# A change to a kernel

A Trainium2 kernel in raw Bass. Each change is traced through the code before it is run; then its result is given, and at the end why.

## The inputs

From the reference program:

~~~python
kernel_name = 'mk_flamingo_gated_d2_seqx_r4_fb84e5'
~~~

The reference program's inputs, by name, type and shape:

~~~text
x: float32 [16, 100, 512]
ctx_512: float32 [16, 361, 128]
g_xattn: float32 [2]
g_ffn: float32 [2]
L0_xattn_Wq: float32 [2048, 512]
L0_xattn_w_kc_q: float32 [16, 128, 384]
L0_xattn_w_kc_kv: float32 [16, 128, 128]
L0_xattn_W_qr: float32 [16, 384, 64]
L0_xattn_W_kr: float32 [16, 128, 64]
L0_xattn_Wo: float32 [512, 2048]
L0_ffn_w_gate: float32 [2048, 512]
L0_ffn_w_up: float32 [2048, 512]
L0_ffn_w_down: float32 [512, 2048]
L1_xattn_Wq: float32 [512, 512]
L1_xattn_Wkv_expand: float32 [1024, 128]
L1_xattn_Wout: float32 [512, 512]
L1_ffn_Wr: float32 [512, 7]
L1_ffn_br: float32 [7]
L1_ffn_gate_bias: float32 [7]
L1_ffn_Wup: float32 [7, 512, 512]
L1_ffn_bup: float32 [7, 512]
L1_ffn_Wgate: float32 [7, 512, 512]
L1_ffn_bgate: float32 [7, 512]
L1_ffn_Wdown: float32 [7, 512, 512]
L1_ffn_bdown: float32 [7, 512]
L1_ffn_Wsu: float32 [512, 512]
L1_ffn_bsu: float32 [512]
L1_ffn_Wsg: float32 [512, 512]
L1_ffn_bsg: float32 [512]
L1_ffn_Wsd: float32 [512, 512]
L1_ffn_bsd: float32 [512]
~~~

## The kernel

This version passes the check below. Parts that the changes do not touch are left out, as marked.

~~~python
from contextlib import ExitStack
import concourse.bass as bass
from concourse import mybir
from concourse.alu_op_type import AluOpType as ALU
F32 = mybir.dt.float32
F32R = mybir.dt.float32r
BF16 = mybir.dt.bfloat16
I32 = mybir.dt.int32
ACT = mybir.ActivationFunctionType
AX = mybir.AxisListType
B, S, D = 16, 100, 512
L, DC = 361, 128
LE = L + L % 2
KC = D // 128
EPS = 1e-5
H0, DK, CQ, R = 16, 128, 384, 64
PAIRS = H0 // 2
CB = CQ // 128
LC, LCN = 121, 3
HB = B // 2
HT = HB * S
NT = 400
GB = NT // S
# ... lines 24 to 29 left out
class Core:
    def __init__(self, nc, ctx):
        self.nc, self.ctx, self.stage_sems = nc, ctx, []
        self.x_all = self.sbuf("residual", [128, B, D])
# ... lines 34 to 36 left out
        self.eps = self.sbuf("eps", [128, 1])
        self.gates = self.sbuf("tanh_gates", [128, 4])
        self.mv_all = self.sbuf("mean_var", [128, B, 2])
        self.rstd_all = self.sbuf("rstd", [128, B])
        self.nmr_all = self.sbuf("minus_mean_rstd", [128, B])
        self.stats_all = self.sbuf("bn_stats", [128, B, 6])
        self.std_all = self.sbuf("std", [128, B])
        self.mv, self.rstd, self.nmr, self.stats, self.std = (
            a[0:S] for a in (self.mv_all, self.rstd_all, self.nmr_all, self.stats_all, self.std_all))
        self.wscale, self.winv = self.sbuf("ffn_w_scale", [128, 3]), self.sbuf("ffn_w_inverse", [128, 3])
        self.packed = (range(0, HT // 128), range(HT // 128, PT))
        self.tile_out = [nc.alloc_semaphore(f"x_tile_stored{t}") for t in range(PT)]
# ... lines 49 to 52 left out
    def load_rows(self, sp, x_next, b):
        sp.wait_ge(self.tile_out[min(b, PT - 1)], 16)
        sp.dma_start(self.x[:, b, :], x_next[b * S:(b + 1) * S, :]).then_inc(self.rows_in[b // GB], 16)
    def spin(self, pe, bank, count):
        for _ in range(count):
            pe.matmul(self.ps[:, bank, 0:128], self.ident[:], self.ident[:], start=True, stop=True)
    def sem(self, name):
        s = self.nc.alloc_semaphore(name)
        self.stage_sems.append(s)
        return s
# ... lines 63 to 66 left out
class NormSems:
    def __init__(self, core, tag):
        self.bn = core.sem(tag + "_bn")
        self.var = core.sem(tag + "_var")
        self.std = core.sem(tag + "_std")
        self.rstd = core.sem(tag + "_rstd")
def norm_stats_dve(dve, core, s, tiles):
    for t in tiles:
        dve.bn_stats(core.stats[:, t, :], core.x[:, t, :]).then_inc(s.bn, 1)
    for k, t in enumerate(tiles):
        dve.wait_ge(s.bn, k + 1)
        dve.bn_aggr(core.mv[:, t, :], core.stats[:, t, :]).then_inc(s.var, 1)
    norm_rstd_dve(dve, core, s.std, s.rstd, tiles)
def norm_rstd_dve(dve, core, std, rstd, tiles, earlier=0, all_rows=False):
    lo, hi = tiles.start, tiles.stop
    dve.wait_ge(std, earlier + 1)
    rows = slice(0, 128 if all_rows else S)
    mean, v, y = core.mv_all[rows, lo:hi, 0], core.mv_all[rows, lo:hi, 1], core.rstd_all[rows, lo:hi]
    tmp, m = core.std_all[rows, lo:hi], core.nmr_all[rows, lo:hi]
    steps = [
        lambda: dve.reciprocal(y, tmp),
        lambda: dve.tensor_tensor(tmp, y, y, ALU.mult),
        lambda: dve.scalar_tensor_tensor(out=tmp, in0=v, scalar=EPS, in1=tmp, op0=ALU.add, op1=ALU.mult),
        lambda: dve.tensor_scalar(tmp, tmp, -0.5, 1.5, ALU.mult, ALU.add),
        lambda: dve.tensor_tensor(y, y, tmp, ALU.mult),
        lambda: dve.scalar_tensor_tensor(out=m, in0=mean, scalar=-1.0, in1=y,
                                         op0=ALU.mult, op1=ALU.mult),
    ]
# ... lines 95 to 100 stand in the diff
                   ACT.Sqrt, bias=core.eps[0:S, 0:1]).then_inc(s.std, 1)
def latent_attention(core, x_in, x_rows, ctx_in, g_x, g_f, w_pack, rope_q, rope_k, w_ffn, w_quant):
    nc, ps = core.nc, core.ps
    tag = "la_"
    RUNS = 2 * PAIRS
    with ExitStack() as own:
        def sb(name, shape, dt=F32):
            return core.sbuf(tag + name, shape, dt, own)
        def sem(name):
            return core.sem(tag + name)
# ... lines 111 to 136 left out
        FIRST_SUM, EACH_SUM, FIRST_SIGN, EACH_SIGN = 1, 6, PAIRS + 1, 5
        raw_all = wts[1][:, 0:HB * LCN * DC].rearrange("p (b c d) -> p b c d", b=HB, c=LCN)
        CUTS = (3 * 128, 3 * 128 - HT % 128)
        RUN = 2 * CB * NT
        XN_AT = 4 * (HT - CUTS[1])
# ... lines 142 to 145 left out
        xn = [flat[0:S, i * RUN + XN_AT:i * RUN + XN_AT + D] for i in range(2)]
# ... lines 147 to 153 stand in the diff
        w_first, w_in = sem("first_weights_in"), [sem(f"weights_in{i}") for i in range(2)]
# ... lines 155 to 179 left out
        TILES0 = HT // 128
# ... lines 181 to 194 left out
        def chunks_of(n, again):
            first, each = (FIRST_SIGN, EACH_SIGN) if again else (FIRST_SUM, EACH_SUM)
# ... lines 197 to 209 left out
        def outs_at(n):
            lo = 13 if ends_half(n) else 15
# ... lines 212 to 219 left out
        def ctx_of(n, run, low):
            lo, hi = tokens_of(n, run)
            each = 2 * (hi - lo)
            return ctx_all[:, run, low * each:(low + 1) * each].rearrange("p (h s) -> p h s", h=2)
        def pieces(n, b):
            for run in range(2):
                lo, hi = (max(a, c) for a, c in zip(tokens_of(n, run), (b * S, 0)))
                hi = min(hi, (b + 1) * S)
# ... lines 228 to 233 left out
        def delta(n, run, k):
            lo, hi = (v + n // PAIRS * HT for v in tokens_of(n, run))
# ... lines 236 to 266 left out
        with nc.Block() as block:
            @block.sync
            def _(sp):
                sp.dma_start(core.x_all[:, 0:GB, :], x_in[:, 0:GB, :]).then_inc(x_loaded[0], 16)
                sp.dma_start(wts[0][:, 0:W_R], w_pack[0, :, 0:W_R]).then_inc(w_first, 16)
                sp.dma_start(core.x_all[:, GB:HB, :], x_in[:, GB:HB, :]).then_inc(x_loaded[1], 16)
# ... lines 273 to 278 left out
                def load_chunk(c):
                    m, lo, width = chunks[c]
# ... lines 281 to 293 left out
                def refill_signs(n, which):
                    for c in chunks_of(n, True)[which]:
                        m, lo, width = chunks[c]
# ... lines 297 to 332 left out
            def _(pool):
# ... lines 334 to 657 left out
            def _(act):
                def norm(t):
                    if t % HB >= 2:
                        act.wait_ge(x_t, t - 1)
                    act.activation(xn[t % 2], core.x[:, t, :], ACT.Identity, bias=core.nmr[:, t:t + 1],
                                   scale=core.rstd[:, t:t + 1]).then_inc(normed, 1)
# ... lines 664 to 688 left out
                def std(part):
                    ts = slice(PARTS[part].start, PARTS[part].stop)
                    act.wait_ge(x_var, PARTS[part].stop)
                    act.activation(core.std[:, ts], core.mv[:, ts, 1], ACT.Sqrt,
                                   bias=core.eps[0:S, 0:1]).then_inc(x_std, 1)
                def chunk(n, k):
                    for again in (False, True):
# ... lines 696 to 698 left out
                        m, lo, width = chunks[c]
# ... lines 700 to 707 left out
                def pair(n):
# ... lines 709 to 735 left out
                    for s in slots(n):
                        if s < ITEMS:
# ... lines 738 to 740 left out
                            act.activation(prob[:, s % 4, 0:L], ps[0:S, s % 2, 0:L], ACT.Exp,
                                           bias=nmax[:, s % 4:s % 4 + 1],
# ... lines 743 to 808 left out
            def _(dve):
                def stats(t):
# ... lines 811 to 828 left out
                def rope(n, u, c):
# ... lines 830 to 835 left out
                    if starts_half(n) and k == 0:
                        dve.wait_ge(x_t, n // PAIRS * HB + HB)
# ... lines 838 to 896 left out
                def pair(n):
# ... lines 898 to 915 left out
                    if n == RUNS - 1:
                        for t in core.packed[0]:
                            dve.wait_ge(x_bn, B + t + 1)
                            dve.bn_aggr(core.mv_all[:, t, :], core.stats_all[:, t, :]).then_inc(x_var, 1)
# ... lines 920 to 935 left out
                    qk_low(n, 0, 1)
# ... lines 937 to 943 stand in the diff
                                              negate=True).then_inc(s_max, 1)
# ... lines 945 to 969 left out
                        if s == TILE_AT + 2 and tile_of(n) is not None:
                            t = tile_of(n)
                            dve.wait_ge(f_add, t + 1)
                            dve.bn_stats(core.stats_all[:, t, :], core.x_all[:, t, :]).then_inc(x_bn, 1)
# ... lines 974 to 1024 left out
PT = -(-B * S // 128)
FIRST = 4
def rows_of_tile(t):
    return min(128, B * S - t * 128)
def quantised_ffn(core, w_quant, x_next, shared, w_att, ctx_in):
# ... lines 1030 to 1032 left out
    with ExitStack() as own:
        def sb(name, shape, dt=F32):
            return core.sbuf(tag + name, shape, dt, own)
        def sem(name):
            return core.sem(tag + name)
# ... lines 1038 to 1041 left out
        xmax, xscale, xinv = sb("x_max", [128, PT]), sb("x_scale", [128, PT]), sb("x_inverse", [128, PT])
        gscale, uscale = sb("gate_scale", [128, PT]), sb("up_scale", [128, PT])
# ... lines 1044 to 1047 left out
        XB = 3
        xn, xq = sb("xn", [128, XB, D]), sb("xn_quant", [128, 2, D], BF16)
        h = sb("hidden", [128, 2, DI])
        hq = sb("hidden_quant", [128, 2, DI], BF16)
# ... lines 1052 to 1059 stand in the diff
        g_psum, u_psum, g_out, u_out = sem("gate_psum"), sem("up_psum"), sem("gate_out"), sem("up_out")
        h_part = sem("h_part_absmax")
# ... lines 1062 to 1066 left out
        def psx(t):
            n = rows_of_tile(t)
# ... lines 1069 to 1073 left out
        with nc.Block() as block:
            @block.sync
            def _(sp):
# ... lines 1077 to 1080 left out
                for t in range(PT):
                    sp.wait_ge(o_add, t + 1)
                    n = rows_of_tile(t)
                    sp.dma_start(x_next[t * 128:t * 128 + n, :], core.x_all[0:n, t, :]).then_inc(core.tile_out[t], 16)
# ... lines 1085 to 1087 left out
            def _(pool):
                pool.memset(rnd[:], ROUND).then_inc(consts, 1)
# ... lines 1090 to 1096 stand in the diff
                                       core.nmr_all[0:n, t:t + 1], ALU.mult, ALU.add).then_inc(n_done, 1)
                for t in range(FIRST):
                    norm(t)
                for t in range(FIRST, PT):
                    n = rows_of_tile(t)
                    norm(t)
                    pool.wait_ge(n_inv, t + 1)
                    pool.tensor_scalar(xn[0:n, t % XB, :], xn[0:n, t % XB, :], xinv[0:n, t:t + 1], ROUND,
# ... lines 1105 to 1107 left out
            def _(pe):
                def turn_x(t):
# ... lines 1110 to 1119 left out
                    mm.then_inc(x_t, 1)
# ... lines 1121 to 1146 left out
                def narrow(t):
                    n = rows_of_tile(t)
# ... lines 1149 to 1152 left out
                    pe.wait_ge(x_done, min(PT, t + FIRST))
                    pe.wait_ge(t_out, t * 2 + 2)
                    for i in range(IC):
# ... lines 1156 to 1162 stand in the diff
                for t in range(PT):
                    widen(t, range(NC - 1))
                    if t:
                        turn(t - 1)
                        if t + FIRST - 1 < PT:
# ... lines 1168 to 1171 left out
                turn(PT - 1)
# ... lines 1173 to 1183 stand in the diff
                def widen(t, c):
                    n = rows_of_tile(t)
# ... lines 1186 to 1190 left out
                def turn(t):
                    n = rows_of_tile(t)
# ... lines 1193 to 1197 left out
                def scaled(t):
                    n, par = rows_of_tile(t), t % 2
# ... lines 1200 to 1207 stand in the diff
                    act.wait_ge(n_inv, t + 1)
                    act.activation(xn[0:n, t % XB, :], xn[0:n, t % XB, :], ACT.Identity, bias=rnd[0:n, 0:1],
# ... lines 1210 to 1216 stand in the diff
                    for c in range(NC - 1):
                        widen(t, c)
                    if t:
                        turn(t - 1)
                        if t + FIRST - 1 < PT:
# ... lines 1222 to 1224 left out
                turn(PT - 1)
            @block.vector
            def _(dve):
# ... lines 1228 to 1242 left out
                def x_quantise(t):
                    n = rows_of_tile(t)
                    dve.wait_ge(n_mul, t + 1)
                    if t >= 2:
                        dve.wait_ge(x_t, t - 1)
# ... lines 1248 to 1279 left out
                def add(t):
                    n = rows_of_tile(t)
                    dve.wait_ge(o_psum, t + 1)
                    x = core.x_all[0:n, t, :]
                    dve.scalar_tensor_tensor(out=x, in0=ps[0:n, 6 + t % 2, :], scalar=oscale[0:n, t % 2:t % 2 + 1],
                                             in1=x, op0=ALU.mult, op1=ALU.add).then_inc(o_add, 1)
                def batch_stats(g, half):
                    dve.wait_ge(core.rows_in[g], 16 * GB)
                    for b in range(2):
# ... lines 1289 to 1295 stand in the diff
                    x_scales(t)
# ... lines 1297 to 1311 stand in the diff
                        widen(t, c)
# ... lines 1313 to 1318 stand in the diff
                                    batch_stats(g, steps.index(t - 1))
                    h_scales(t)
                    if t + FIRST < PT:
# ... lines 1322 to 1327 stand in the diff
    return wa
# ... lines 1329 to 1357 left out
def causal_attention(core, wa, x_next):
    nc, ps = core.nc, core.ps
    tag = "ca_"
    with ExitStack() as own:
        def sb(name, shape, dt=F32):
            return core.sbuf(tag + name, shape, dt, own)
        def sem(name):
            return core.sem(tag + name)
        w, lat = wa.all, wa.lat[0:S]
        xn = sb("xn", [S, 2, D])
# ... lines 1368 to 1376 left out
        maskb, identb = sb("mask_bf16", [S, 2, S], BF16), sb("identity_bf16", [S, S], BF16)
# ... lines 1378 to 1384 stand in the diff
        v_psum, v_out = sem("v_psum"), sem("v_out")
# ... lines 1386 to 1389 left out
        o_psum, o_add, n_bn, late_bn = sem("out_psum"), sem("out_added"), sem("new_bn"), sem("late_bn")
        LATE, LATE_AT = B - GB, 4
        ITEMS = B * KC
# ... lines 1393 to 1398 stand in the diff
                 ("q", 1), ("k", 3), ("q", 2), ("v", 0), ("q", 3), ("v", 1), ("v", 2), ("v", 3)]
        NF = len(FRONT)
        def front_bank(k):
            return 6 + k % 2
        def score_banks(j):
            return slice(j % 2 * 2, j % 2 * 2 + 2)
# ... lines 1405 to 1412 left out
        def front_at(s):
            return (s // NF + 1, s % NF) if s < NF * (GROUPS - 1) else None
        with nc.Block() as block:
            @block.sync
            def _(sp):
                for b in (LATE + 1, LATE + 2, LATE, LATE + 3):
# ... lines 1419 to 1424 stand in the diff
                                   pattern=[[-1, S]], channel_multiplier=1).then_inc(mask_zero, 1)
                pool.memset(even[:], 0.0).then_inc(parity, 1)
                pool.wait_ge(parity, 1)
                for h in range(HPB):
                    pool.memset(even[h * HD:(h + 1) * HD, h % 2:h % 2 + 1], 1.0).then_inc(consts, 1)
                    pool.wait_ge(consts, 1 + h)
                pool.wait_ge(mask_zero, 2)
# ... lines 1432 to 1451 stand in the diff
                    if piece and FRONT[piece[1]][0] == "x":
                        t = piece[0] * GB + FRONT[piece[1]][1] + 2
                        if t < min(B, (piece[0] + 1) * GB + 2):
                            norm(t)
# ... lines 1456 to 1458 left out
            def _(pe):
                def front(g, k, n):
                    kind, i = FRONT[k]
                    bank = front_bank(n)
                    if n >= 2:
                        kind2, i2 = FRONT[(n - 2) % NF]
                        pe.wait_ge(*reader(kind2, (n - 2) // NF, i2))
                    if kind == "x":
                        t = g * GB + i
                        pe.wait_ge(normed, t + 1)
                        for c in range(KC):
                            mm = pe.transpose(ps[:, bank, c * S:(c + 1) * S], xn[:, t % 2, c * 128:(c + 1) * 128],
                                              core.ident[0:S, 0:S])
                        mm.then_inc(x_t, 1)
                    elif kind == "k":
                        pe.wait_ge(l_out, g + 1)
                        pe.matmul(ps[:, bank, 0:NT], w[:, A_K + i * 128:A_K + (i + 1) * 128],
                                  latt[:, g * GB:(g + 1) * GB, :].rearrange("p b s -> p (b s)"),
                                  start=True, stop=True).then_inc(k_psum, 1)
                    elif kind == "q":
                        pe.wait_ge(x_low, (g + 1) * GB)
                        for c in range(KC):
                            for j, (a, x) in enumerate(((wa.qh, xth), (wa.qh, xtl), (wa.ql, xth))):
                                mm = pe.matmul(ps[:, bank, 0:NT], a[:, c, i * 128:(i + 1) * 128], x[:, c, :],
                                               start=(c == 0 and j == 0), stop=(c == KC - 1 and j == 2))
                        mm.then_inc(q_psum, 1)
                    else:
                        pe.matmul(ps[0:S, bank, :], latt[:, g * GB + i, :], w[:, A_V:A_ALL],
                                  start=True, stop=True).then_inc(v_psum, 1)
# ... lines 1488 to 1523 left out
                def out(b):
                    pe.wait_ge(m_low, b + 1)
                    for c in range(KC):
                        for k, (a, m) in enumerate(((oh, wa.oh), (oh, wa.ol), (ol, wa.oh))):
# ... lines 1528 to 1530 left out
                for g in range(GROUPS):
# ... lines 1532 to 1538 stand in the diff
                pe.wait_ge(l_out, GROUPS)
                for s in range(SLOTS):
# ... lines 1541 to 1547 left out
                    if piece:
                        front(piece[0], piece[1], NF + s)
# ... lines 1550 to 1552 left out
            def _(act):
                def front(g, k, n):
                    kind, i = FRONT[k]
                    bank = front_bank(n)
                    if kind == "x":
                        t = g * GB + i
                        act.wait_ge(x_t, t + 1)
                        if g:
                            act.wait_ge(q_psum, g * KC)
                        act.copy(xth[:, :, i * S:(i + 1) * S],
                                 ps[:, bank, 0:KC * S].rearrange("p (c s) -> p c s", c=KC)).then_inc(x_high, 1)
                    elif kind == "k":
                        act.wait_ge(k_psum, g * KC + i + 1)
                        if g >= 2:
                            act.wait_ge(s_psum, (g - 1) * GB * KC)
                        for h in range(2):
                            act.activation(kt[:, g % 2, i, :, h, :],
                                           ps[:, bank, 0:NT].rearrange("p (b s) -> p b s", b=GB), ACT.Copy,
                                           scale=even[:, h:h + 1]).then_inc(k_out, 1)
                    elif kind == "q":
                        act.wait_ge(q_psum, g * KC + i + 1)
                        if g >= 2:
                            act.wait_ge(s_psum, (g - 1) * GB * KC)
                        act.activation(qt[:, g % 2, i, :], ps[:, bank, 0:NT], ACT.Copy,
                                       scale=float(HD) ** -0.5).then_inc(q_out, 1)
                    else:
                        b = g * GB + i
                        act.wait_ge(v_psum, b + 1)
                        if b >= VR:
                            act.wait_ge(m_psum, b - VR + 1)
                        act.copy(v[:, b % VR, :], ps[0:S, bank, :]).then_inc(v_out, 1)
# ... lines 1584 to 1592 left out
                def high(b):
                    act.wait_ge(m_psum, b + 1)
                    if b >= 2:
# ... lines 1596 to 1606 stand in the diff
                    act.copy(latt[:, g * GB:(g + 1) * GB, :].rearrange("p b s -> p (b s)"),
                             ps[:, g, 0:NT]).then_inc(l_out, 1)
                for k in range(NF):
                    front(0, k, k)
                for s in range(SLOTS):
                    piece = front_at(s - 1) if s else None
                    if piece:
                        front(piece[0], piece[1], NF + s - 1)
                    if 0 <= s - TURN_AT < ITEMS:
# ... lines 1616 to 1623 stand in the diff
            def _(dve):
                def front(g, k, n):
                    kind, i = FRONT[k]
                    bank = front_bank(n)
                    if kind == "x":
                        dve.wait_ge(x_high, g * GB + i + 1)
                        dve.tensor_tensor(xtl[:, :, i * S:(i + 1) * S],
                                          ps[:, bank, 0:KC * S].rearrange("p (c s) -> p c s", c=KC),
                                          xth[:, :, i * S:(i + 1) * S].bitcast(F32), ALU.subtract).then_inc(x_low, 1)
# ... lines 1633 to 1661 left out
                def stats(t):
# ... lines 1663 to 1680 stand in the diff
                        stats(LATE + s - LATE_AT)
                    if s == LATE_AT + GB:
                        dve.wait_ge(late_bn, 2 * GB)
# ... lines 1684 to 1690 stand in the diff
                    if piece:
                        front(piece[0], piece[1], NF + s - 1)
# ... lines 1693 to 1696 left out
                    if s >= STATS_AT and (s - STATS_AT) % KC == 0:
# ... lines 1698 to 1703 stand in the diff
UP, GATE, DOWN = range(MATS)
BT = 128
BN = 2 * BT
N_TOK = B * S
ROWS = N_TOK + BT
# ... lines 1709 to 1711 left out
NP = (RT - E) // 2
NS = RT - 2 * NP
RB = NP + NS
# ... lines 1715 to 1717 left out
OWN = 6
XR = OWN + 2 * KC
# ... lines 1720 to 1747 left out
    return next(j for j in range(SH, BLOCKS) if is_pair(j) and version_of(j) == v)
# ... lines 1749 to 1752 left out
def expert_ffn(core, w_exp, b_exp, b_down, w_router, b_router, order, tokens, out):
    nc, ps = core.nc, core.ps
    tag = "ex_"
    rows = nc.dram_tensor("normed_rows", (ROWS, D), F32).ap()
    table = nc.dram_tensor("slot_table", (BT * RT, 2), I32).ap()
    with ExitStack() as own:
        def sb(name, shape, dt=F32):
            return core.sbuf(tag + name, shape, dt, own)
        def sem(name):
            return core.sem(tag + name)
        raw = sb("raw_weights", [128, MATS, KC * D])
        wh, wl = sb("weights_high", [128, MATS, KC * D], F32R), sb("weights_low", [128, MATS, KC * D], F32R)
        xn_own = sb("xn", [S, OWN, D])
# ... lines 1766 to 1780 left out
        bias, bsel = sb("biases", [128, EA, 2 * KC]), sb("block_biases", [128, RB + 1, 2 * KC])
# ... lines 1782 to 1789 left out
        one, two, hit = sb("first", [S, B, E]), sb("second", [S, B, E]), sb("hit", [S, B, E])
        both, earlier = sb("chosen", [S, B, E]), sb("earlier_in_tile", [S, B, E])
        top = sb("top", [S, B])
        before, ones = sb("before", [S, S]), sb("ones", [S, 128])
        count, upto = sb("count", [128, E, B]), sb("count_upto", [128, E, B])
        restart = sb("restart", [128, E, B])
        tiles, pairs, odd = sb("tiles", [128, E]), sb("pairs", [128, E]), sb("odd_tile", [128, E])
# ... lines 1797 to 1806 left out
        ns = NormSems(core, tag)
# ... lines 1808 to 1811 left out
        small_in, consts, tri_one = sem("small_in"), sem("consts"), sem("before_one")
        bias_zero, bias_split, pg_zero, pg_split = sem("bias_zero"), sem("bias_split"), sem("probs_zero"), sem("probs_split")
        normed = [sem("normed_even"), sem("normed_odd")]
        x_t, x_out = sem("x_transposed"), [sem("x_t_out_even"), sem("x_t_out_odd")]
        x_routed, lt_out, lg_done = sem("x_routed"), sem("logits_t_out"), sem("logits_done")
        rows_out = [sem(f"rows_out{k}") for k in range(XR)]
# ... lines 1818 to 1854 left out
        def xn(t):
            k = t % XR
            if k < OWN:
                return xn_own[:, k, :]
            m, k = divmod(k - OWN, KC)
            return raw[0:S, GATE + m, k * D:(k + 1) * D]
# ... lines 1861 to 1871 left out
        with nc.Block() as block:
            @block.sync
            def _(sp):
# ... lines 1875 to 1879 left out
                def rows_of(j):
                    n = tiles_of(j)
                    last = min(B - 1, (BN * j + BT * n - 1) // S)
# ... lines 1883 to 1899 left out
                for t in range(B):
                    sp.wait_ge(normed[t % 2], t // 2 + 1)
                    sp.dma_start(rows[t * S:(t + 1) * S, :], xn(t)).then_inc(rows_out[t % XR], 16)
# ... lines 1903 to 1908 left out
                sp.wait_ge(consts, 2)
                sp.dma_start(rows[N_TOK:ROWS, :], zero[:]).then_inc(rows_pad, 16)
# ... lines 1911 to 1946 left out
            def _(act):
# ... lines 1948 to 1958 left out
                def row_norm(t):
                    if t >= XR:
                        act.wait_ge(rows_out[t % XR], 16 * (t // XR))
                        act.wait_ge(x_t, t - XR + 1)
                    act.activation(xn(t), core.x[:, t, :], ACT.Identity, bias=core.nmr[:, t:t + 1],
                                   scale=core.rstd[:, t:t + 1]).then_inc(normed[1], 1)
                def turned(t):
                    g = t // GB
                    act.wait_ge(x_t, t + 1)
# ... lines 1968 to 1980 left out
                def up_high(j):
                    n = width(j)
                    act.wait_ge(bias_ready, 1 if j < SH else 2)
                    for c in range(KC):
                        act.wait_ge(u_psum, j * KC + c + 1)
                        dst = uh if is_pair(j) else us
                        act.activation(dst[:, c, :], upb(j, c, n), ACT.Identity, bias=bias_of(j, UP, c)).then_inc(u_high, 1)
                        if c == 1 and (j == 0 or new_weights(j)):
                            high(version_of(j), GATE)
                def gate(j):
                    n = width(j)
                    for c in range(KC + 1):
                        if c < KC:
# ... lines 1994 to 1996 left out
                            act.activation(sg[:, c % 2, 0:n], gateb(c, n), ACT.Silu, bias=bias_of(j, GATE, c)).then_inc(g_silu, 1)
# ... lines 1998 to 2008 left out
                def first_out(j):
                    tile = first_tile(j)
# ... lines 2011 to 2022 stand in the diff
                        logits(t // GB - 1)
# ... lines 2024 to 2048 left out
            def _(dve):
                done = [0]
                def step(ins):
                    done[0] += 1
                    ins.then_inc(step_done, 1)
                    dve.wait_ge(step_done, done[0])
# ... lines 2055 to 2249 left out
                def own():
                    blocks_e = [128, RB, E]
                    at, last = seq[:, E + NP:E + RB], odd_end[:, E - 1:E]
# ... lines 2253 to 2281 left out
                    dve.tensor_scalar(owner[:], owner[:], float(E - 1), None, ALU.min).then_inc(owners, 1)
# ... lines 2283 to 2289 left out
                def choose_biases():
                    blocks_e = [128, RB, E]
                    for k in range(2 * KC):
                        step(dve.tensor_tensor(past[:], mine[:], bias[:, 0:E, k].unsqueeze(1).to_broadcast(blocks_e), ALU.mult))
# ... lines 2294 to 2299 left out
                def turned(t):
                    g = t // GB
                    dve.wait_ge(x_t, t + 1)
                    if g >= 2:
# ... lines 2304 to 2314 stand in the diff
                dve.wait_ge(small_in, 80)
                dve.wait_ge(bd_in, 48)
                dve.tensor_copy(bsel[:, 0, :], bias[:, E, :]).then_inc(bias_ready, 1)
# ... lines 2318 to 2321 left out
                dve.wait_ge(consts, 6)
# ... lines 2323 to 2328 left out
                for j in range(BLOCKS):
                    if j == SH:
                        dve.wait_ge(tab_in, 16)
                    work, steps = {0: (placing, 4), 1: (owning, 2), 2: (owning, 2),
# ... lines 2333 to 2350 left out
                    if j + 2 < BLOCKS:
# ... lines 2352 to 2370 stand in the diff
                pool.memset(before[:], 1.0).then_inc(tri_one, 1)
                pool.wait_ge(tri_one, 2)
                pool.affine_select(out=before[:], in_=before[:], compare_op=ALU.is_gt, fill=0.0, base=0,
                                   pattern=[[1, S]], channel_multiplier=-1).then_inc(consts, 1)
                pool.memset(restart[:], 1.0).then_inc(tri_one, 1)
                pool.wait_ge(tri_one, 3)
                pool.memset(restart[:, :, 0:1], 0.0).then_inc(consts, 1)
# ... lines 2378 to 2441 left out
            def _(pe):
# ... lines 2443 to 2562 left out
                def turn_x(t):
                    pe.wait_ge(normed[t % 2], t // 2 + 1)
# ... lines 2565 to 2569 left out
                    mm.then_inc(x_t, 1)
# ... lines 2571 to 2587 left out
                def rank():
                    pe.wait_ge(consts, 5)
                    pe.wait_ge(chosen, 1)
# ... lines 2591 to 2597 stand in the diff
                        pe.wait_ge(small_in, 80)
                    if t % GB == 1 and t > GB:
# ... lines 2600 to 2621 left out
        core = Core(nc, ctx)
# ... lines 2623 to 2637 left out
def layouts(np, inputs):
# ... lines 2639 to 2683 left out
    bias = np.stack([np.concatenate([a["L1_ffn_" + n], a["L1_ffn_" + m][None]], 0)
# ... lines 2685 to 2706 left out
~~~

## The check

Each version is built for the chip and then run in the instruction-level simulator with its race detector on. The run must end, and the outputs must be finite and agree with the reference within bounds. A version can fail by a data race, a semaphore race, a deadlock, NaN or inf, wrong values, a read of memory that it has not written, or a refusal by the build. The simulator fills memory that was never written with NaN and refuses most reads of bytes that still belong to an earlier tile. The race detector takes semaphore waits and drains, with what follows from them, as order. Queue order serves between TensorE's matmuls and transposes, except in the row-tile case below; on another engine it does not order a compute instruction's write after an earlier compute instruction's read, whatever the distance. It also counts as data races, when nothing orders them, two engines on one PSUM bank and 32-partition quadrant, reads included; two matmuls from different row tiles of one tiling mode into one bank and quadrant; and two Pool instructions in which different Q7 cores both read or both write the same 16 partitions, the cores being counted from each operand's start partition. A wait on an engine's compute instruction covers its earlier compute instructions. Most reads of SBUF or PSUM bytes last written under another tensor's name are refused, padding included.

## Change 1, to the kernel above

~~~diff
--- before.py
+++ after.py
@@ -95,6 +95,34 @@
     for k, step in enumerate(steps):
         step().then_inc(rstd, 1)
         dve.wait_ge(rstd, earlier * len(steps) + k + 1)
+ROOTS = 16
+GUESS = float(0x5F3759DF)
+def root_steps(dve, core, roots, tiles, earlier=0, all_rows=False):
+    lo, hi = tiles.start, tiles.stop
+    rows = slice(0, 128 if all_rows else S)
+    mean, v, y = core.mv_all[rows, lo:hi, 0], core.mv_all[rows, lo:hi, 1], core.rstd_all[rows, lo:hi]
+    tmp, m = core.std_all[rows, lo:hi], core.nmr_all[rows, lo:hi]
+    newton = [
+        lambda: dve.tensor_tensor(tmp, y, y, ALU.mult),
+        lambda: dve.scalar_tensor_tensor(out=tmp, in0=v, scalar=EPS, in1=tmp, op0=ALU.add, op1=ALU.mult),
+        lambda: dve.tensor_scalar(tmp, tmp, -0.5, 1.5, ALU.mult, ALU.add),
+        lambda: dve.tensor_tensor(y, y, tmp, ALU.mult),
+    ]
+    steps = [
+        lambda: dve.tensor_scalar(m, v, EPS, None, ALU.add),
+        lambda: dve.tensor_scalar(y.bitcast(I32), m.bitcast(I32), 1, None, ALU.logical_shift_right),
+        lambda: dve.tensor_scalar(y.bitcast(I32), y.bitcast(I32), -1.0, GUESS, ALU.mult, ALU.add),
+    ] + 3 * newton + [
+        lambda: dve.scalar_tensor_tensor(out=m, in0=mean, scalar=-1.0, in1=y,
+                                         op0=ALU.mult, op1=ALU.mult),
+    ]
+    for k, step in enumerate(steps):
+        step().then_inc(roots, 1)
+        dve.wait_ge(roots, earlier * ROOTS + k + 1)
+        yield
+def go_on(work, n=ROOTS):
+    for _ in range(n):
+        next(work, None)
 def norm_stats_act(act, core, s, tiles):
     act.wait_ge(s.var, len(tiles))
     act.activation(core.std[:, tiles.start:tiles.stop], core.mv[:, tiles.start:tiles.stop, 1],
@@ -147,7 +175,7 @@
         x_loaded, const_ready = [sem(f"x_loaded{i}") for i in range(3)], sem("const_ready")
         kv_loaded, tab_q, tab_k, gates_in = sem("kv_loaded"), sem("rope_q_in"), sem("rope_k_in"), sem("gates_in")
         gates, ident_zero = sem("gates"), sem("ident_zero")
-        x_bn, x_var, x_std, x_rstd = sem("x_bn"), sem("x_var"), sem("x_std"), sem("x_rstd")
+        x_bn, x_var, x_std, x_rstd, x_roots = (sem("x_" + n) for n in ("bn", "var", "std", "rstd", "tile_roots"))
         turn, kept, kv_roped = sem("turn"), sem("kept"), sem("kv_roped")
         kv_t, kv_high, kv_low = sem("kv_transposed"), sem("kv_high"), sem("kv_low")
         normed, x_t, x_high, x_low = sem("normed"), sem("x_transposed"), sem("x_high"), sem("x_low")
@@ -937,7 +965,12 @@
                     rope(n, 3, 0)
                     if n == 0:
                         norm_rstd_dve(dve, core, x_std, x_rstd, PARTS[2], 2)
+                    if n == RUNS - 1:
+                        dve.wait_ge(x_var, B + TILES0)
+                        rooting = root_steps(dve, core, x_roots, range(TILES0), 0, True)
                     for s in slots(n):
+                        if n == RUNS - 1:
+                            go_on(rooting, 1)
                         if s < ITEMS:
                             dve.wait_ge(s_psum, n * ITEMS + s + 1)
                             dve.tensor_reduce(nmax[:, s % 4:s % 4 + 1], ps[0:S, s % 2, 0:L], AX.X, ALU.max,
@@ -1052,8 +1085,9 @@
         hqt = sb("hidden_quant_t", [128, 2, IC, 128], BF16)
         wa = AttentionWeights(core, shared)
         loaded = [sem(f"w_loaded{i}") for i in range(3)]
-        consts, var, std, rstd = sem("consts"), sem("mean_var"), sem("std"), sem("rstd")
-        n_bn = sem("x_stats")
+        consts, var, rstd = sem("consts"), sem("mean_var"), sem("rstd")
+        n_bn, b_var = sem("x_stats"), sem("batch_mean_var")
+        BATCH_ROOT = 10
         n_done, n_max, n_scale, n_inv, n_mul, n_q = (sem(n) for n in (
             "normed", "x_absmax", "x_scale", "x_inverse", "x_scaled", "x_quant"))
         x_t, x_done, scales = sem("x_transposed"), sem("x_t_out"), sem("scales")
@@ -1090,7 +1124,8 @@
                 pool.tensor_copy(identb[:], core.ident[:]).then_inc(consts, 1)
                 def norm(t):
                     n = rows_of_tile(t)
-                    pool.wait_ge(rstd, 6 if t < core.packed[1][0] else 12)
+                    if t >= core.packed[1][0]:
+                        pool.wait_ge(rstd, ROOTS)
                     if t >= XB:
                         pool.wait_ge(n_q, t - XB + 1)
                     pool.tensor_scalar(xn[0:n, t % XB, :], core.x_all[0:n, t, :], core.rstd_all[0:n, t:t + 1],
@@ -1156,7 +1191,7 @@
                         mm = pe.matmul(ps[0:n, 6 + t % 2, :], hqt[:, t % 2, i, 0:n], wq[:, DOWN, i * D:(i + 1) * D],
                                        start=(i == 0), stop=(i == IC - 1))
                     mm.then_inc(o_psum, 1)
-                core.spin(pe, 0, 18)
+                core.spin(pe, 0, 8)
                 pe.wait_ge(consts, 2)
                 for t in range(FIRST):
                     turn_x(t)
@@ -1173,11 +1208,6 @@
                 narrow(PT - 1)
             @block.scalar
             def _(act):
-                def root(lo, hi, earlier):
-                    if earlier:
-                        act.wait_ge(var, earlier)
-                    act.activation(core.std_all[:, lo:hi], core.mv_all[:, lo:hi, 1], ACT.Sqrt,
-                                   bias=core.eps[:, 0:1]).then_inc(std, 1)
                 def x_turned(t):
                     act.wait_ge(x_t, t + 1)
                     act.copy(xqt[:, :, cols(t)], psx(t)).then_inc(x_done, 1)
@@ -1200,8 +1230,6 @@
                     act.wait_ge(h_small, t * 3 + 2)
                     act.activation(h[0:n, par, :], h[0:n, par, :], ACT.Identity, bias=rnd[0:n, 0:1],
                                    scale=hinv[0:n, par:par + 1]).then_inc(h_mul, 1)
-                lo = core.packed[1][0]
-                root(0, lo, 0)
                 act.wait_ge(consts, 2)
                 for t in range(FIRST):
                     n = rows_of_tile(t)
@@ -1210,7 +1238,6 @@
                                    scale=xinv[0:n, t:t + 1]).then_inc(n_mul, 1)
                     if t:
                         x_turned(t - 1)
-                root(lo, PT, PT - lo)
                 x_turned(FIRST - 1)
                 for t in range(PT):
                     act.wait_ge(scales, 2 * t + 2)
@@ -1289,7 +1316,6 @@
                         b += g * GB + 2 * half
                         dve.bn_stats(core.stats[:, b, :], core.x[:, b, :]).then_inc(n_bn, 1)
                 lo = core.packed[1][0]
-                norm_rstd_dve(dve, core, std, rstd, range(lo), 0, True)
                 dve.tensor_scalar(dscale[:], core.wscale[:, DOWN:DOWN + 1], core.gates[:, 2:3], None,
                                   ALU.mult).then_inc(n_bn, 1)
                 for t in range(FIRST):
@@ -1297,15 +1323,9 @@
                     if t:
                         x_quantise(t - 1)
                 x_quantise(FIRST - 1)
-                for k in range(1, len(core.packed)):
-                    for t in core.packed[k]:
-                        n = rows_of_tile(t)
-                        dve.bn_stats(core.stats_all[0:n, t, :], core.x_all[0:n, t, :]).then_inc(n_bn, 1)
-                for t in range(lo, PT):
-                    n = rows_of_tile(t)
-                    dve.wait_ge(n_bn, t - lo + 2)
-                    dve.bn_aggr(core.mv_all[0:n, t, :], core.stats_all[0:n, t, :]).then_inc(var, 1)
-                norm_rstd_dve(dve, core, std, rstd, range(lo, PT), 1, True)
+                LATE_STATS = {(0, 1): 2, (0, 2): 2, (0, 3): 1, (1, 0): 1, (1, 1): 1}
+                seen = lo
+                late, first = root_steps(dve, core, rstd, range(lo, PT), 0, True), root_steps(dve, core, rstd, range(GB), 1)
                 for t in range(PT):
                     dve.wait_ge(scales, 2 * t + 2)
                     for c in range(NC):
@@ -1313,6 +1333,20 @@
                         if c == 0 and FIRST <= t + FIRST - 1 < PT:
                             if t:
                                 x_quantise(t + FIRST - 1)
+                        for i in range(seen, seen + LATE_STATS.get((t, c), 0)):
+                            n = rows_of_tile(i)
+                            dve.bn_stats(core.stats_all[0:n, i, :], core.x_all[0:n, i, :]).then_inc(n_bn, 1)
+                        seen += LATE_STATS.get((t, c), 0)
+                        if (t, c) == (1, 2):
+                            for i in range(lo, PT):
+                                n = rows_of_tile(i)
+                                dve.wait_ge(n_bn, i - lo + 2)
+                                dve.bn_aggr(core.mv_all[0:n, i, :], core.stats_all[0:n, i, :]).then_inc(var, 1)
+                            dve.wait_ge(var, PT - lo)
+                        if (t, c) in ((1, 3), (2, 0), (2, 1)):
+                            go_on(late, 6)
+                        if t == BATCH_ROOT + 1:
+                            go_on(first, 4)
                         if c == 1:
                             for g, steps in enumerate(((7, 8), (11, 12))):
                                 if t - 1 in steps:
@@ -1322,6 +1356,11 @@
                         x_scales(t + FIRST)
                     if t:
                         add(t - 1)
+                    if t == BATCH_ROOT:
+                        dve.wait_ge(n_bn, PT - lo + 1 + GB)
+                        for b in range(GB):
+                            dve.bn_aggr(core.mv[:, b, :], core.stats[:, b, :]).then_inc(b_var, 1)
+                        dve.wait_ge(b_var, GB)
                     h_quantise(t)
                 batch_stats(1, 1)
                 add(PT - 1)
@@ -1378,7 +1417,7 @@
         even = sb("head_is_even", [128, 2])
         mx, sm, rs = sb("maxima", [S, 4, HPB]), sb("sums", [S, 4, HPB]), sb("rsums", [S, 4, HPB])
         mask_zero, consts, parity = sem("mask_zero"), sem("consts"), sem("parity")
-        var, std, rstd = sem("mean_var"), sem("std"), sem("rstd")
+        var, rstd = sem("mean_var"), sem("rstd")
         normed, x_t, x_high, x_low = sem("normed"), sem("x_transposed"), sem("x_high"), sem("x_low")
         l_t, l_out = sem("latents_transposed"), sem("latents_t_out")
         q_psum, q_out, k_psum, k_out = sem("q_psum"), sem("q_out"), sem("k_psum"), sem("k_out")
@@ -1393,6 +1432,7 @@
         TURN_AT, MIX_AT, OUT_AT = 3, 7, 9
         STATS_AT = OUT_AT + 2
         SLOTS = ITEMS + STATS_AT - KC + 1
+        NEXT_AT = SLOTS - 6
         T_BANK, M_BANK = 4, 5
         O_BANK = M_BANK
         FRONT = [("x", 0), ("x", 1), ("x", 2), ("x", 3), ("k", 0), ("k", 1), ("q", 0), ("k", 2),
@@ -1419,6 +1459,15 @@
                     core.load_rows(sp, x_next, b)
             @block.gpsimd
             def _(pool):
+                def norm(t):
+                    if t >= 2:
+                        pool.wait_ge(x_t, t - 1)
+                    if t >= GB:
+                        pool.wait_ge(rstd, 2 * ROOTS if t >= LATE else ROOTS)
+                    pool.tensor_scalar(xn[:, t % 2, :], core.x[:, t, :], core.rstd[:, t:t + 1],
+                                       core.nmr[:, t:t + 1], ALU.mult, ALU.add).then_inc(normed, 1)
+                norm(0)
+                norm(1)
                 pool.memset(mask[:], 0.0).then_inc(mask_zero, 1)
                 pool.wait_ge(mask_zero, 1)
                 pool.affine_select(out=mask[:], in_=mask[:], compare_op=ALU.is_ge, fill=FAR, base=0,
@@ -1432,20 +1481,12 @@
                 pool.tensor_copy(identb[:], core.ident[0:S, 0:S]).then_inc(consts, 1)
                 for h in range(2):
                     pool.tensor_copy(maskb[:, h, :], mask[:]).then_inc(consts, 1)
-                pool.wait_ge(rstd, 6)
-                def norm(t):
-                    if t >= 2:
-                        pool.wait_ge(x_t, t - 1)
-                    if t >= LATE:
-                        pool.wait_ge(rstd, 12)
-                    pool.tensor_scalar(xn[:, t % 2, :], core.x[:, t, :], core.rstd[:, t:t + 1],
-                                       core.nmr[:, t:t + 1], ALU.mult, ALU.add).then_inc(normed, 1)
                 def normalise(j):
                     pool.wait_ge(s_rec, j + 1)
                     k = p[:, j % PR, :].rearrange("p (h s) -> p h s", h=HPB)
                     pool.tensor_tensor(k, k, rs[:, j % 4, :].unsqueeze(2).to_broadcast([S, HPB, S]),
                                        ALU.mult).then_inc(s_norm, 1)
-                for t in range(GB + 2):
+                for t in range(2, GB + 2):
                     norm(t)
                 for s in range(SLOTS):
                     piece = front_at(s)
@@ -1532,7 +1573,6 @@
                     for t in range(GB):
                         mm = pe.transpose(ps[:, g, t * S:(t + 1) * S], lat[:, g * GB + t, :], core.ident[0:S, 0:S])
                     mm.then_inc(l_t, 1)
-                core.spin(pe, 7, 12)
                 pe.wait_ge(consts, 7)
                 for k in range(NF):
                     front(0, k, k)
@@ -1596,11 +1636,6 @@
                         act.wait_ge(o_psum, b - 1)
                     act.activation(oh[:, b % 2].rearrange("p c s -> p (c s)"), ps[:, M_BANK, 0:KC * S], ACT.Copy,
                                    scale=core.gates[:, 1:2]).then_inc(m_high, 1)
-                def root(lo, hi):
-                    act.wait_ge(var, hi)
-                    act.activation(core.std[:, lo:hi], core.mv[:, lo:hi, 1], ACT.Sqrt,
-                                   bias=core.eps[0:S, 0:1]).then_inc(std, 1)
-                root(0, LATE)
                 act.wait_ge(consts, 7)
                 for g in range(GROUPS):
                     act.wait_ge(l_t, g + 1)
@@ -1616,8 +1651,6 @@
                         turn(s - TURN_AT)
                     if s < ITEMS:
                         exp(s)
-                    if s == LATE_AT + GB:
-                        root(LATE, B)
                     if s >= MIX_AT and (s - MIX_AT) % KC == 0 and (s - MIX_AT) // KC < B:
                         high((s - MIX_AT) // KC)
             @block.vector
@@ -1663,18 +1696,28 @@
                     dve.bn_stats(core.stats[:, t, :], core.x[:, t, :]).then_inc(late_bn, 1)
                 def spread(t):
                     dve.bn_aggr(core.mv[:, t, :], core.stats[:, t, :]).then_inc(var, 1)
+                for k in range(GB):
+                    front(0, k, k)
+                for t in range(GB, 2 * GB):
+                    spread(t)
                 dve.wait_ge(core.rows_in[2], 16 * GB)
                 for t in range(LATE - GB, LATE):
                     stats(t)
                 dve.wait_ge(late_bn, GB)
-                for t in range(LATE):
+                for t in range(2 * GB, LATE):
                     spread(t)
-                norm_rstd_dve(dve, core, std, rstd, range(LATE))
-                for k in range(NF):
-                    front(0, k, k)
+                dve.wait_ge(var, LATE - GB)
+                go_on(root_steps(dve, core, rstd, range(GB, LATE)))
+                last, following = root_steps(dve, core, rstd, range(LATE, B), 1), root_steps(dve, core, rstd, range(LATE), 2)
                 for s in range(SLOTS):
                     if s < ITEMS:
                         less_max(s)
+                    if s > LATE_AT + GB + 1:
+                        go_on(last, 1)
+                    if s == NEXT_AT:
+                        dve.wait_ge(var, B - GB + LATE)
+                    if s >= NEXT_AT:
+                        go_on(following, 3)
                     if s == LATE_AT:
                         dve.wait_ge(core.rows_in[3], 16 * GB)
                     if LATE_AT <= s < LATE_AT + GB:
@@ -1684,7 +1727,7 @@
                         for t in range(LATE, B):
                             spread(t)
                     if s == LATE_AT + GB + 1:
-                        norm_rstd_dve(dve, core, std, rstd, range(LATE, B), 1)
+                        dve.wait_ge(var, B - GB)
                     if 1 <= s <= ITEMS:
                         sums(s - 1)
                     piece = front_at(s - 1) if s else None
@@ -1698,6 +1741,9 @@
                         b = (s - STATS_AT) // KC
                         dve.wait_ge(o_add, b + 1)
                         dve.bn_stats(core.stats[:, b, :], core.x[:, b, :]).then_inc(n_bn, 1)
+                        if 1 <= b <= LATE:
+                            dve.wait_ge(n_bn, b)
+                            dve.bn_aggr(core.mv[:, b - 1, :], core.stats[:, b - 1, :]).then_inc(var, 1)
 E = 7
 EA = E + 1
 MATS = 3
@@ -2011,12 +2057,12 @@
                     act.wait_ge(d_psum, tile + 1)
                     y_wait(act, tile)
                     act.activation(y[:, tile % YS, :], ps[:, 4, :], ACT.Copy, scale=scale_of(j, 0)).then_inc(y_act, 1)
-                norm_stats_act(act, core, ns, range(B))
-                act.wait_ge(ns.rstd, 6)
                 row_norm(1)
                 row_norm(3)
                 for t in range(0, B, 2):
                     if t + 5 < B:
+                        if t + 5 >= B - GB:
+                            act.wait_ge(ns.rstd, ROOTS)
                         row_norm(t + 5)
                     turned(t)
                     if t % GB == 2 and t > GB:
@@ -2304,11 +2350,14 @@
                         dve.wait_ge(x_routed, g - 1)
                     dve.tensor_copy(xt[:, g % 2, :, t % GB * S:(t % GB + 1) * S],
                                     ps[:, t % 4, 0:KC * S].rearrange("p (k s) -> p k s", k=KC)).then_inc(x_out[1], 1)
-                for t in range(B):
+                for t in range(B - GB, B):
                     dve.bn_aggr(core.mv[:, t, :], core.stats[:, t, :]).then_inc(ns.var, 1)
-                norm_rstd_dve(dve, core, ns.std, ns.rstd, range(B))
+                dve.wait_ge(ns.var, GB)
+                last = root_steps(dve, core, ns.rstd, range(B - GB, B))
+                go_on(last, 4)
                 for t in range(1, B, 2):
                     turned(t)
+                    go_on(last, 4)
                     if t == 13:
                         low(0, UP)
                 block_low(0)
@@ -2352,19 +2401,24 @@
                         block_low(j + 2)
             @block.gpsimd
             def _(pool):
+                def row_norm(t):
+                    if t >= XR:
+                        pool.wait_ge(rows_out[t % XR], 16 * (t // XR))
+                        pool.wait_ge(x_t, t - XR + 1)
+                    if t >= B - GB:
+                        pool.wait_ge(ns.rstd, ROOTS)
+                    pool.tensor_scalar(xn(t), core.x[:, t, :], core.rstd[:, t:t + 1],
+                                       core.nmr[:, t:t + 1], ALU.mult, ALU.add).then_inc(normed[0], 1)
+                row_norm(0)
+                row_norm(2)
                 pool.memset(bd[:], 0.0).then_inc(bias_zero, 1)
                 pool.memset(zero[:], 0.0).then_inc(consts, 1)
                 pool.iota(tab[:].rearrange("p j c -> p (j c)"), pattern=[[0, 2 * RT]], base=N_TOK,
                           channel_multiplier=1).then_inc(tri_one, 1)
                 pool.wait_ge(tri_one, 1)
                 pool.memset(tab[:, :, 1:2].bitcast(F32), 0.0).then_inc(consts, 1)
-                pool.wait_ge(ns.rstd, 6)
-                for t in range(0, B, 2):
-                    if t >= XR:
-                        pool.wait_ge(rows_out[t % XR], 16 * (t // XR))
-                        pool.wait_ge(x_t, t - XR + 1)
-                    pool.tensor_scalar(xn(t), core.x[:, t, :], core.rstd[:, t:t + 1],
-                                       core.nmr[:, t:t + 1], ALU.mult, ALU.add).then_inc(normed[0], 1)
+                for t in range(4, B, 2):
+                    row_norm(t)
                 pool.memset(pg[:], 1.0).then_inc(consts, 1)
                 pool.memset(pgr[:].bitcast(F32), 0.0).then_inc(pg_zero, 1)
                 pool.memset(ones[:], 1.0).then_inc(consts, 1)
@@ -2591,7 +2645,7 @@
                     flat = both[:].rearrange("p b e -> p (b e)")
                     pe.matmul(ps[0:S, 6, 0:B * E], before[:], flat, start=True, stop=True)
                     pe.matmul(ps[:, 6, B * E:2 * B * E], ones[:], flat, start=True, stop=True).then_inc(ranked, 1)
-                core.spin(pe, 7, 20)
+                core.spin(pe, 7, 4)
                 for t in range(B):
                     turn_x(t)
                     if t == GB:
~~~

### Trace

1. The diff, hunk by hunk.
 - New `root_steps` (a generator over `mv_all`, `rstd_all`, `std_all`, `nmr_all`) and `go_on`.
 - Latent attention: semaphore `x_roots`; roots of tiles 0..5 spread over the last pair's slots.
 - FFN semaphores: `std` removed, `b_var` added, `BATCH_ROOT = 10`.
 - FFN Pool `norm`: waits `rstd` at 16, only for tiles from 6.
 - FFN PE spin on bank 0 cut to 8; both ACT roots removed.
 - FFN DVE: late stats and roots spread over (t, c); batches 0..3 aggregated at t=10 and rooted at t=11.
 - Causal attention: `std` removed, `NEXT_AT`; Pool `norm(0)`, `norm(1)` first, `norm` waits 16 or 32; spin on bank 7 and ACT roots removed.
 - Causal DVE: x fronts first, root of 4..11 at once, `last` one step per slot, `following` three per slot from `NEXT_AT`, and `bn_aggr` beside the `n_bn` stats.
 - Expert: rows 0..11 normalised without a wait, the root of 12..15 interleaved with `turned`, spin cut to 4.

2. The generator. Steps: 3 + 3*4 + 1 = 16 = `ROOTS`. Each `next` issues one step, then waits for `earlier * ROOTS + k + 1`, so every same-engine read after a write has a semaphore. `m` holds v+EPS until the last step replaces it, and the Newton steps take v from `mv_all`. For the guess, y's bits are i*(-1)+0x5F3759DF in fp32. The Trainium skill states that the Vector ALU computes in fp32, exact only below 2^24, so about 64 units of error on about 1e9 remain. That is a tiny relative error in a guess already off by a few percent. Three Newton trips shrink 3.4% to about 2e-3, 5e-6, then rounding. The values are sound.

3. Latent attention. Is `x_var` at B+6 reachable? The last pair issues six `bn_aggr` first, after the 16 of the normal parts, which makes 22. Old readers of `rstd_all[:, 0:6]` are ACT's `norm(t)`, and DVE later waits `x_t` for the whole half, which follows those norms. The length of `slots(RUNS - 1)` is left out; it must be at least 16, and `if s < ITEMS` suggests that it runs past `ITEMS`.

4. FFN. `PT` = 13, lo = 6. `LATE_STATS` adds 2+2+1+1+1 = 7 tiles, 6..12, done by (1,1). `n_bn` is then 1+7 = 8, and `bn_aggr` waits 2..8. `go_on(late, 6)` three times gives 18 calls for 16 steps, done at (2,1). Does Pool's `norm(6)` block DVE before that? At t=2, c=0 DVE runs `x_quantise(5)`, which needs Pool's scaling of tile 5, and that precedes `norm(6)` on Pool. `x_scales(6)` comes only after t=2's c loop, when `rstd` is 16. No cycle.
 Batches 0..3: `batch_stats(0, ·)` runs at t=8 and t=9, so `n_bn` = 12 at t=10, equal to `PT - lo + 1 + GB`. At t=11 four steps per c cover 16 with four chunks (`NC` is left out, but the key (0,3) implies at least four). Tiles 0..3 were normalised long before, ordered through `n_mul` in `x_quantise`.

5. Causal attention, start. `norm(0)` and `norm(1)` use roots made in the FFN block. DVE's x fronts 0..3 need `norm(0..3)`, none of which waits on `rstd`. `spread(4..7)` and `spread(8..11)` raise `var` to 8 = `LATE - GB`. The root then takes `rstd` to 16, which frees `norm(4)`. No cycle here. Dropping DVE's `front` calls for k, q and v pieces matters only if that function acts on them; ACT's code evacuates all of those, and the rest of DVE's is left out.

6. Causal attention, `last`. DVE at s=8 issues `spread(12..15)`, making `var` 12, and s=9 waits for it. Then `if s > LATE_AT + GB + 1: go_on(last, 1)` runs from s=10. Step 1 is at s=10, step 9 at s=18, step 16 at s=25. So `rstd` reaches 32 only in DVE slot 25. Before the change DVE's whole part of the root ran in slot 9.

7. When does Pool ask for it? `FRONT` has 16 entries, so NF = 16. Pool's slot 18 has `front_at(18)` = (2, 2), which is ("x", 2), and t = 2*4+2+2 = 12 < min(16, 14). Thus `norm(12)` is called in Pool slot 18 and executes `pool.wait_ge(rstd, 2 * ROOTS if t >= LATE else ROOTS)`, that is 32. Slots 16 and 17 call `norm(10)` and `norm(11)`, which need 16 only. Can DVE reach slot 25 while Pool stands in slot 18?

8. Following the wait. `normalise` is called after the norm piece in Pool's slot, in the three omitted lines 1456 to 1458; whether it takes j = s-1 or s, items from 17 or 18 on remain unnormalised. It writes `p` in place, so the transpose of that item must follow `s_norm`. ACT's slot body is printed: `turn(s - TURN_AT)` precedes `exp(s)`, with `TURN_AT` = 3. At ACT slot 20 (or 21), `turn(17)` (or 18) evacuates a transpose that cannot exist yet, so `exp(20)` (or 21) is never issued. DVE's slot 21 (or 22) runs `sums(20)` (or 21), which needs that exponential. DVE stops there, having issued 12 or 13 of the 16 steps.

9. Is there a way out? The body of PE's `turn` is left out. If PE ran ahead on scores, there are only two sets of score banks (`j % 2 * 2`), and ACT is held in any case. The only sources of `rstd` are DVE's steps, so at slot 22 its value is at most 16+13 = 29 < 32. Pool waits for DVE, DVE for ACT, ACT for PE's transpose, and PE for Pool. The Trainium skill describes the Scalar and Vector queues as strict FIFO, so nothing behind the blocked instruction can pass it.

10. Remaining places. `following`: `bn_aggr` for b-1 = 0..11 ends at s = 11+48 = 59, so `var` = 24 = `B - GB + LATE` before s=66; six slots times 3 gives 18 calls for 16 steps. Expert: `ns.var` reaches 4; steps 4 + 3*4 = 16 finish after `turned(5)`, which needs only rows up to 5. ACT first waits before `row_norm(13)` and Pool before `row_norm(12)`. Neither closes a cycle. The shortened spins come first on PE in their blocks, and nobody reads what they write.

11. Weighing. The arithmetic, the FFN counts and the expert counts hold. The fault met is the wait of `norm(12)` for 32 in Pool slot 18 against a root that ends in DVE slot 25, with a pipeline coupling of about three slots. It depends on slot order alone, so it holds on every schedule. The forecast is a hang in the causal attention block.

Verdict before the run: it deadlocks (chance of passing: 4 in 100).

### Result

The version deadlocked.

~~~text
DeadlockException: Deadlock detected!
simulate(): machine quiescent with 8 timeline(s) still parked — deadlock:
  Core 0: PE waits for PL, PL waits for DVE, DVE waits for PE.
  Core 0: PE is stuck at I-16295 (EventSemaphore, just before kernel.py:1550): ca_probs_normed (Sem140) is 17 and must be >= 18. PL I-15590 (TensorTensor, kernel.py:1487) would add 1, but comes 1 instruction after I-15588, where PL is stuck; 46 more instructions would add to it.
  Core 0: PL is stuck at I-15588 (TensorScalarPtr, kernel.py:1467): ca_rstd (Sem121) is 27 and must be >= 32. DVE I-18332 (TensorTensor, kernel.py:106) would add 1, but comes 3 instructions after I-18328, where DVE is stuck; 20 more instructions would add to it.
  Core 0: DVE is stuck at I-18328 (TensorReduce, kernel.py:1670): ca_scores (Sem134) is 21 and must be >= 22. PE I-16309 (Matmult, kernel.py:1542) would add 1, but comes 11 instructions after I-16295, where PE is stuck; 42 more instructions would add to it.
  Core 0: SP is stuck at I-18921 (EventSemaphore, just after kernel.py:55): barrier_Pool_Activation_PE_DVE_SP_release (Sem97) is 0 and must be >= 1. PL I-18924 (EventSemaphore, just before kernel.py:64) would add 4, but comes 57 instructions after I-15588, where PL is stuck; 2 more instructions would add to it.
  Core 0: ACT is stuck at I-17645 (EventSemaphore, just before kernel.py:1629): ca_probs_t_psum (Sem141) is 17 and must be >= 18. PE I-16299 (Matmult, kernel.py:1550) would add 1
~~~

## Trying a fix

Steps 6 to 9 found it: PL's `norm(12)` needs `ca_rstd` 32, but DVE, stuck in `less_max(21)`, gave eleven steps in slots 10 to 20, hence 27. A repair must finish `last` earlier; two steps per slot end at 17 and keep the spreading.

~~~diff
--- before.py
+++ after.py
@@ -1714,5 +1714,5 @@
                         less_max(s)
                     if s > LATE_AT + GB + 1:
-                        go_on(last, 1)
+                        go_on(last, 2)
                     if s == NEXT_AT:
                         dve.wait_ge(var, B - GB + LATE)
~~~

Sixteen steps at two a slot from slot 10 end in slot 17, and the failing run shows DVE finishing slot 20 while Pool stands at `norm(12)`, so 32 arrives with three slots to spare. The counts of `following`, 24 for `var` and 18 calls, stay as they are. The remaining risk is a fault that the hang hid, in the later slots or the expert block, whose omitted lines leave some doubt, and the value bounds. Chance of passing: 83 in 100.

The patched version passed the check.

The run confirms that two steps a slot, ending in slot 17, supply `rstd` 32 in time, and that no fault hidden behind the hang fails this check; the patched version was not run on a chip. The patch cures the fault with every wait kept. It gives up part of the thin spreading, eight slots in place of sixteen. The try's "must finish `last` earlier" is too strong. Tile 12 belongs to `front_at(32)` = (3, 0), while the one-step root would end in DVE slot 25, so a later call of `norm(12)` and `norm(13)` on Pool is another possible place to mend (not run).

## Why change 1 failed

A count that another engine waits for has to be complete before that engine's wait holds up the pipeline that the producer needs for its own next slots. Before the change all six `rstd` steps of this root ran in DVE slot 9, well ahead of Pool slot 18.

A chip would hang too (not run). The code's semaphore counts close the cycle, and the Trainium skill gives Vector and GpSimd queues as strict FIFO, and TensorE reorders only weight loads.

The trace in hindsight. The forecast was right, with the right wait and root. Steps 6 and 7 decided it.

Step 8 is false in "DVE's slot 21 (or 22) runs `sums(20)` (or 21)" as the stopping point: DVE stops earlier in slot 21, at `less_max(21)`. Its "12 or 13 of the 16 steps" should be 11. Step 9's "DVE for ACT, ACT for PE's transpose" is not the cycle: DVE waits for PE directly.

Steps 8 and 9 rested on left-out Pool and PE lines. The failing run settles that Pool's slot 18 normalises item 17 and that PE's scores stop too. The patched version bears out that an earlier end of `last` is enough.

To carry over. When a block of steps is spread over the slots of a software pipeline, compute the slot in which its last step runs and compare it with the slot of the first wait for its full count on the other engine, allowing only the few slots by which the engines can drift apart.
